# A change to a kernel

A Trainium2 kernel in Tile for eight cores. Each change is traced through the code before it is run; then its result is given, and at the end why.

## The inputs

From the reference program:

~~~python
kernel_name = 'mk_xattn_ffn_d1_seqx_r8_9e0a65'
~~~

The reference program's inputs, by name, type and shape, before any split over the cores:

~~~text
x: bfloat16 [32, 56, 256]
ctx_1024: bfloat16 [32, 1500, 128]
L0_xattn_Wq: bfloat16 [256, 256]
L0_xattn_bq: bfloat16 [256]
L0_xattn_Wk: bfloat16 [128, 256]
L0_xattn_bk: bfloat16 [256]
L0_xattn_Wv: bfloat16 [128, 256]
L0_xattn_bv: bfloat16 [256]
L0_xattn_Wkv_dca: bfloat16 [128, 512]
L0_xattn_bkv_dca: bfloat16 [512]
L0_xattn_qn_w: bfloat16 [16]
L0_xattn_qn_b: bfloat16 [16]
L0_xattn_kn_w: bfloat16 [16]
L0_xattn_kn_b: bfloat16 [16]
L0_xattn_kn_dca_w: bfloat16 [16]
L0_xattn_kn_dca_b: bfloat16 [16]
L0_xattn_Wo: bfloat16 [256, 256]
L0_xattn_bo: bfloat16 [256]
L0_ffn_Wr: bfloat16 [256, 32]
L0_ffn_Wg: bfloat16 [32, 256, 176]
L0_ffn_Wu: bfloat16 [32, 256, 176]
L0_ffn_Wd: bfloat16 [32, 176, 256]
L0_ffn_Wsg: bfloat16 [256, 704]
L0_ffn_Wsu: bfloat16 [256, 704]
L0_ffn_Wsd: bfloat16 [704, 256]
L0_ffn_Wse: bfloat16 [256, 1]
~~~

## The kernel

This version passes the check below. Parts that the changes do not touch are left out, as marked.

~~~python
import numpy as np
import contextlib
import ml_dtypes
import concourse.bass as bass
from concourse import mybir
BF = mybir.dt.bfloat16
F32 = mybir.dt.float32
AF = mybir.ActivationFunctionType
ALU = mybir.AluOpType
AX = mybir.AxisListType
ALL8 = ("core_a", "core_b", "hbm")
G8 = [list(range(8))]
def input_shard_spec():
    return {
        "L0_ffn_Wg": (ALL8, None, None),
        "L0_ffn_Wu": (ALL8, None, None),
        "L0_ffn_Wd": (ALL8, None, None),
    }
def bc(ap, axis, n):
    sh = list(ap.shape)
    sh[axis] = n
    return ap.broadcast_to(sh)
def _consts():
# ... lines 24 to 26 left out
    cols, off = {}, 0
    parts = []
    def put(name, arr):
        nonlocal off
        m = np.zeros((128, arr.shape[1]), np.float32)
        m[: arr.shape[0]] = arr
        cols[name] = (off, arr.shape[1])
        off += arr.shape[1]
        parts.append(m)
    put("ident", np.eye(128))
    blkv = np.zeros((128, 2, 32))
    for hf in range(2):
# ... lines 39 to 48 left out
    for hf in range(2):
        rep[8 * hf + p // 16, hf, p] = 1
    put("rep", rep.reshape(32, 256))
    first = off
# ... lines 53 to 59 left out
    put("iota", np.tile(np.arange(32)[None, :], (128, 1)))
# ... lines 61 to 63 left out
BOUND_SQ = 225.0
def kernel(tc, ins, outs):
    nc = tc.nc
    V, S, T, P = nc.vector, nc.scalar, nc.tensor, nc.gpsimd
    ET = mybir.EngineType
    W = {k.replace("L0_xattn_", "").replace("L0_ffn_", ""): v for k, v in ins.items()}
    out = outs[0]
    blob, cols, nfirst = _consts()
    NB = blob.shape[1]
    cst_d = nc.inline_tensor(blob, name="cblob")
    wl_np = (np.arange(8)[None, :] < np.arange(8)[:, None]).astype(ml_dtypes.bfloat16)
    wl_d = nc.inline_tensor(wl_np, name="wltab")
    with contextlib.ExitStack() as es:
        cp = es.enter_context(tc.tile_pool(name="cp", bufs=1))
        wp = es.enter_context(tc.tile_pool(name="wp", bufs=2))
        ps_s = es.enter_context(tc.tile_pool(name="ps_s", bufs=2, space=bass.MemoryType.PSUM))
        ps_z = es.enter_context(tc.tile_pool(name="ps_z", bufs=1, space=bass.MemoryType.PSUM))
        ps_w = es.enter_context(tc.tile_pool(name="ps_w", bufs=2, space=bass.MemoryType.PSUM))
        ps_b = es.enter_context(tc.tile_pool(name="ps_b", bufs=1, space=bass.MemoryType.PSUM))
        es.enter_context(tc.manual_schedule(engines={ET.PE, ET.Activation, ET.DVE, ET.SP, ET.Pool}))
        def wps(shape, dt=F32):
            return ps_w.tile(shape, dt, tag="w", name="w")
        def bps_(shape, dt=F32):
            return ps_b.tile(shape, dt, tag="b", name="b")
        def sps(shape, dt=F32):
            return ps_s.tile(shape, dt, tag="s", name="s")
        def mm(out_, lhsT, rhs, start, stop):
            T.matmul(out_, lhsT, rhs, start=start, stop=stop, skip_group_check=True)
        ctx = ins["ctx_1024"]
        xj = ins["x"][:, :, :].rearrange("(i a r) t c -> r a t i c", r=8, a=2)
        xt = cp.tile([128, 2, 256], BF, name="xt")
        C = cp.tile([128, NB], BF, name="C")
        Wq_t = cp.tile([128, 2, 256], BF, name="Wq_t")
        Wcat = cp.tile([128, 4, 256], BF, name="Wcat")
        Wo_t = cp.tile([128, 2, 256], BF, name="Wo_t")
        braw = cp.tile([128, 8], BF, name="braw")
        nvr = cp.tile([1, 4, 16], BF, name="nvr")
        nvec = cp.tile([128, 4], BF, name="nvec")
        rows = cp.tile([1, 3, 256], BF, name="rows")
        yT = cp.tile([128, 4, 1536], BF, name="yT")
        yd = cp.tile([128, 128], BF, name="yd")
        wl = cp.tile([128, 8], BF, name="wl")
        Wr_t = cp.tile([128, 2, 33], BF, name="Wr_t")
        Wsg = cp.tile([128, 2, 704], BF, name="Wsg")
        Wsu = cp.tile([128, 2, 704], BF, name="Wsu")
        Wsd = cp.tile([88, 8, 256], BF, name="Wsd")
        Wg = cp.tile([128, 4, 2, 176], BF, name="Wg")
        Wu = cp.tile([128, 4, 2, 176], BF, name="Wu")
        Wd = cp.tile([88, 4, 2, 256], BF, name="Wd")
        def cc(name, rows_=128):
            o, n = cols[name]
            return C[0:rows_, o : o + n]
        vecs = ("qn_w", "qn_b", "kn_w", "kn_dca_w")
        for i in (0, 2):
            nc.scalar.dma_start(out=nvr[:, i, :], in_=W[vecs[i]][:].unsqueeze(0))
        for i in (3, 1):
            P.dma_start(out=nvr[:, i, :], in_=W[vecs[i]][:].unsqueeze(0))
        V.memset(xt[32:64], 0.0)
        V.memset(xt[96:128], 0.0)
        nc.scalar.dma_start(out=Wcat[:, 0, :], in_=W["Wk"][:, :])
        P.dma_start(out=Wcat[:, 1, :], in_=W["Wv"][:, :])
        pid_s = nc.sync.partition_id()
        pid_a = nc.scalar.partition_id()
        def load_y(j):
            src = ctx[bass.ds(pid_s + 8 * j, 1), :, :].rearrange("a t c -> (a t) c")
            nc.sync.dma_start_transpose(out=yT[:, j, 0:1408], in_=src[0:1408, :])
            nc.sync.dma_start_transpose(out=yT[:, j, 1408:1488], in_=src[1404:1484, :])
        load_y(0)
        for a in range(2):
            nc.scalar.dma_start(out=xt[64 * a : 64 * a + 56], in_=xj[bass.ds(pid_a, 1), a].rearrange("o t i c -> (o t) i c"))
        P.dma_start(out=C[:, 0:nfirst], in_=cst_d[:, 0:nfirst])
        P.dma_start(out=Wq_t[:], in_=W["Wq"][:, :].rearrange("(k p) n -> p k n", p=128))
        P.dma_start(out=rows[:, 0, :], in_=W["bq"][:].unsqueeze(0))
        for hf, nm in ((0, "bk"), (1, "bv")):
            b2 = W[nm][:].rearrange("(h two d) -> two h d", two=2, d=16)
            nc.sync.dma_start(out=braw[:, hf : hf + 1], in_=b2[0].unsqueeze(2))
        for i in range(4):
            P.dma_start(out=nvec[:, i : i + 1], in_=bc(W[vecs[i]][:].unsqueeze(0).unsqueeze(2), 0, 8))
        load_y(1)
        S.preload_act_table_set("natural_log_exp_and_others")
        V.memset(yT[:, :, 1488:1536], 0.0)
        eps6 = cp.tile([128, 1], F32, name="eps6")
        V.memset(eps6[:], 1e-6)
        eps5 = cp.tile([128, 1], F32, name="eps5")
        V.memset(eps5[:], 1e-5)
        onesr = cp.tile([1, 128], BF, name="onesr")
        V.memset(onesr[:], 1.0)
        onesf = cp.tile([1, 128], F32, name="onesf")
        V.memset(onesf[:], 1.0)
        V.memset(yd[:], 0.0)
        pid_v = nc.vector.partition_id()
        def late_loads_1():
            nc.sync.dma_start(out=Wcat[:, 2:4, :].rearrange("p a b -> p (a b)"), in_=W["Wkv_dca"][:, :])
            for j in range(4):
                nc.sync.dma_start(out=yd[32 * j : 32 * j + 16, :], in_=ctx[bass.ds(pid_s + 8 * j, 1), 1484:1500, :].rearrange("a t c -> (a t) c"))
            nc.sync.dma_start(out=rows[:, 2, :], in_=W["bkv_dca"][0:256].unsqueeze(0))
        def late_loads_2():
            load_y(2)
            nc.sync.dma_start(out=rows[:, 1, :], in_=W["bo"][:].unsqueeze(0))
            nc.sync.dma_start(out=Wo_t[:], in_=W["Wo"][:, :].rearrange("(k p) n -> p k n", p=128))
            for hf, nm in ((0, "bk"), (1, "bv")):
                b2 = W[nm][:].rearrange("(h two d) -> two h d", two=2, d=16)
                nc.sync.dma_start(out=braw[:, 4 + hf : 5 + hf], in_=b2[1].unsqueeze(2))
            bd = W["bkv_dca"][:].rearrange("(k p) -> p k", p=128)
            nc.sync.dma_start(out=braw[:, 6:8], in_=bd[:, 2:4])
        def late_loads_3():
            load_y(3)
            nc.sync.dma_start(out=C[:, nfirst:], in_=cst_d[:, nfirst:])
            nc.sync.dma_start(out=wl[:], in_=bc(wl_d[bass.ds(pid_s, 1), :], 0, 128))
            nc.sync.dma_start(out=Wr_t[:, :, 0:32], in_=W["Wr"][:, :].rearrange("(k p) n -> p k n", p=128))
            nc.sync.dma_start(out=Wr_t[:, :, 32:33], in_=W["Wse"][:, :].rearrange("(k p) n -> p k n", p=128))
        def late_loads_4():
            for e in range(4):
                nc.sync.dma_start(out=Wg[:, e], in_=W["Wg"][e].rearrange("(k p) n -> p k n", p=128))
                nc.sync.dma_start(out=Wu[:, e], in_=W["Wu"][e].rearrange("(k p) n -> p k n", p=128))
                nc.sync.dma_start(out=Wd[:, e], in_=W["Wd"][e].rearrange("(k p) n -> p k n", p=88))
            nc.sync.dma_start(out=Wsg[:], in_=W["Wsg"][:, :].rearrange("(k p) n -> p k n", p=128))
            nc.sync.dma_start(out=Wsu[:], in_=W["Wsu"][:, :].rearrange("(k p) n -> p k n", p=128))
            nc.sync.dma_start(out=Wsd[:], in_=W["Wsd"][:, :].rearrange("(k p) n -> p k n", p=88))
        nprod = cp.tile([1, 2, 2, 16], F32, name="nprod")
        nsq = cp.tile([1, 2, 2, 16], F32, name="nsq")
        nred = cp.tile([1, 6], F32, name="nred")
        flag_i = cp.tile([1, 1], mybir.dt.int32, name="flag_i")
        qab = cp.tile([128, 2, 2, 2], F32, name="qab")
        ffc = cp.tile([128, 1], F32, name="ffc")
        V.tensor_tensor(nprod[:], bc(nvr[:, 0:2, :].unsqueeze(2), 2, 2), bc(nvr[:, 2:4, :].unsqueeze(1), 1, 2), ALU.mult)
        V.tensor_tensor(nsq[:], nprod[:], nprod[:], ALU.mult)
        V.reduce_max(nred[:, 0:2], nsq[:, 0], axis=AX.X)
        V.reduce_sum(nred[:, 2:4], nsq[:, 1], axis=AX.X)
        V.reduce_max(nred[:, 4:5], nred[:, 0:4], axis=AX.X)
        V.tensor_scalar(flag_i[:], nred[:, 4:5], BOUND_SQ, None, op0=ALU.is_ge)
        V.tensor_scalar(nred[:, 5:6], nred[:, 4:5], BOUND_SQ, None, op0=ALU.is_lt)
        WKm = cp.tile([128, 16, 16], BF, name="WKm")
        WVm = cp.tile([128, 16, 16], BF, name="WVm")
        wc4 = Wcat[:, 0:2, :].rearrange("p a (h two d) -> p (a h) two d", two=2, d=16)
        wmean = cp.tile([128, 16], F32, name="wmean")
        for hf in range(2):
            h8 = slice(8 * hf, 8 * hf + 8)
            V.reduce_sum(wmean[:, h8], wc4[:, h8, 0, :], axis=AX.X)
            V.tensor_scalar(wmean[:, h8], wmean[:, h8], 1.0 / 16, None, op0=ALU.mult)
            V.tensor_tensor(WKm[:, h8], wc4[:, h8, 0, :], bc(wmean[:, h8].unsqueeze(2), 2, 16), ALU.subtract)
        P.tensor_copy(WVm[:], wc4[:, :, 1, :])
        csc = cp.tile([128, 3], F32, name="csc")
        o = cols["scol"][0]
        V.tensor_copy(csc[:], C[:, o : o + 3])
        ident = cc("ident")
        identf = cp.tile([128, 128], F32, name="identf")
        P.tensor_copy(identf[:], ident)
        Vball = cp.tile([128, 2, 12, 16, 32], BF, name="Vball")
        Vb = [Vball[:, i] for i in range(2)]
        bT = cp.tile([128, 2], F32, name="bT")
        qmask = cp.tile([128, 2, 4, 4], F32, name="qmask")
        st = cp.tile([128, 2, 6], F32, name="qst")
        mv = cp.tile([128, 2, 2], F32, name="qmv")
        rs = cp.tile([128, 2], F32, name="qrs")
        xln = cp.tile([128, 2, 256], BF, name="xln")
        xlT = cp.tile([128, 2, 2, 128], BF, name="xlT")
        def input_ln(i, norm=True):
            V.bn_stats(st[:, i], xt[:, i, :])
            V.bn_aggr(mv[:, i], st[:, i])
            S.activation(rs[:, i : i + 1], mv[:, i, 1:2], AF.Ln, bias=eps5[:])
            S.activation(rs[:, i : i + 1], rs[:, i : i + 1], AF.Exp, scale=-0.5)
            if norm:
                V.tensor_scalar(xln[:, i, :], xt[:, i, :], mv[:, i, 0:1], rs[:, i : i + 1], op0=ALU.subtract, op1=ALU.mult)
        def bias_cols():
            bps = wps([128, 2])
            mm(bps[:], cc("cent"), braw[:, 0:2], True, True)
            V.tensor_copy(bT[:], bps[:])
        qn = cp.tile([128, 2, 16, 16], F32, name="qn")
        QB = [cp.tile([128, 2, 4, 4, 56], BF if m == 0 else F32, name="QB%d" % m) for m in range(2)]
        hmq = cp.tile([128, 2, 2, 16], F32, name="hmq")
        tqs = cp.tile([128, 2, 2, 2, 64], F32, name="tqs")
        def coefs():
            fp = bps_([128, 1])
            mm(fp[:], onesf[0:1, :], nred[0:1, 5:6], True, True)
            V.tensor_copy(ffc[:], fp[:])
            V.scalar_tensor_tensor(qab[:, 1], bc(nvec[:, 0:2].unsqueeze(2), 2, 2), 0.25, bc(nvec[:, 2:4].unsqueeze(1), 1, 2), op0=ALU.mult, op1=ALU.mult)
            V.tensor_scalar(qab[:, 0], qab[:, 1], ffc[:, 0:1], None, op0=ALU.mult)
            m4 = bc(bc(cc("m4").unsqueeze(1).unsqueeze(1), 1, 2), 2, 4)
            V.tensor_tensor(qmask[:], bc(qab[:].rearrange("p g i m -> p g (i m)").unsqueeze(3), 3, 4), m4, ALU.mult)
        def xl_transpose(J, alloc):
            tp = alloc([128, 2, 128], BF)
            for k in range(2):
                T.transpose(tp[:, k, :], xln[:, J, 128 * k : 128 * k + 128], ident)
            V.tensor_copy(xlT[:, J], tp[:])
        def head_ln_1(dst, src, mm_, n):
            V.reduce_sum(mm_[:, 0], src, axis=AX.X)
            V.tensor_scalar(mm_[:, 0], mm_[:, 0], 1.0 / 16, None, op0=ALU.mult)
            V.tensor_tensor(dst, src, bc(mm_[:, 0].unsqueeze(2), 2, 16), ALU.subtract)
            sq = wp.tile([128, n, 16], F32, tag="hsq", name="hsq", bufs=1)
            S.activation(sq[:], dst, AF.Square)
            return sq
        def head_ln_2(dst, mm_, sq):
            vv = mm_[:, 1]
            V.reduce_sum(vv, sq[:], axis=AX.X)
            S.activation(vv, vv, AF.Ln, bias=eps6[:], scale=1.0 / 16)
            S.activation(vv, vv, AF.Exp, scale=-0.5)
            V.tensor_tensor(dst, dst, bc(vv.unsqueeze(2), 2, 16), ALU.mult)
        def build_q(m, j0, nj, h4, eng, plain=0):
            J = j0 // 2
            src = tqs[:, J, :, j0 % 2 : j0 % 2 + nj, 0:56]
            eng.tensor_scalar(QB[m][:, :, j0 : j0 + nj, h4, :], src, qmask[:, plain, m, h4 : h4 + 1], qmask[:, plain, 2 + m, h4 : h4 + 1], op0=ALU.mult, op1=ALU.add)
        def q_path(J, alloc):
            qps = alloc([128, 16, 16])
            q2 = qps[:].rearrange("p a b -> p (a b)")
            for k in range(2):
                mm(q2, xlT[:, J, k, :], Wq_t[:, k, :], k == 0, False)
            mm(q2, onesr[0:1, :], rows[:, 0, :], False, True)
            sq = head_ln_1(qn[:, J], qps[:], hmq[:, J], 16)
            yield
            head_ln_2(qn[:, J], hmq[:, J], sq)
            yield
            if J:
                yield
            tq = alloc([128, 2, 128])
            for k in range(2):
                T.transpose(tq[:, k, :], qn[:, J, 8 * k : 8 * k + 8, :].rearrange("p a b -> p (a b)"), identf[:])
            S.activation(tqs[:, J].rearrange("p k a t -> p k (a t)"), tq[:], AF.Copy)
            yield
        kst = {}
        def k_alloc(j):
            kst[j] = dict(
                kc=wp.tile([128, 2, 1536], BF, tag="kc", name="kc"),
                sq=wp.tile([128, 2, 1536], BF, tag="sq", name="sq", bufs=1),
            )
        def k_unit(j, c, hf, evac, sqeng, kp=None, nt=4):
            d = kst[j]
            cs = slice(512 * c, 512 * c + 512)
            if kp is None:
                kp = wps([128, 512])[:]
            w2 = WKm[:, 8 * hf : 8 * hf + 8, :].rearrange("p a b -> p (a b)")
            m = 128 // nt
            for q in range(nt):
                mm(kp[m * q : m * q + m], w2[:, m * q : m * q + m], yT[:, j, cs], True, True)
            kc, sq = d["kc"], d["sq"]
            if evac == "v":
                V.tensor_scalar(kc[:, hf, cs], kp, bT[:, hf : hf + 1], None, op0=ALU.add)
            else:
                S.activation(kc[:, hf, cs], kp, AF.Identity, bias=bT[:, hf : hf + 1])
            if sqeng == "p":
                P.tensor_tensor(sq[:, hf, cs], kc[:, hf, cs], kc[:, hf, cs], ALU.mult)
            elif sqeng == "v":
                V.tensor_tensor(sq[:, hf, cs], kc[:, hf, cs], kc[:, hf, cs], ALU.mult)
            else:
                S.activation(sq[:, hf, cs], kp, AF.Square, bias=bT[:, hf : hf + 1])
        def k_var(j, chunks, alloc=wps):
            d = kst[j]
            o_ = cols["blkv"][0]
            vp = alloc([128, 512])
            d["vp"] = vp
            for hf in range(2):
                for n_, c in enumerate(chunks):
                    mm(vp[32 * n_ : 32 * n_ + 32, :], C[:, o_ + 32 * hf : o_ + 32 * hf + 32], d["sq"][:, hf, 512 * c : 512 * c + 512], hf == 0, hf == 1)
        def k_rstd(j, chunks):
            d = kst[j]
            lnv = wp.tile([96, 512], F32, tag="lnv", name="lnv", bufs=1)
            rstd = wp.tile([96, 512], BF, tag="rstd", name="rstd")
            d["rstd"] = rstd
            r = 32 * len(chunks)
            S.activation(lnv[0:r], d["vp"][0:r], AF.Ln, bias=eps6[0:r, :])
            S.activation(rstd[0:r], lnv[0:r], AF.Exp, scale=-0.5)
        def k_rep(j, chunks):
            d = kst[j]
            d["rep"] = wp.tile([128, 2, 1536], BF, tag="rep", name="rep", bufs=1)
            for n_, c in enumerate(chunks):
                for hf in range(2):
                    src = d["rstd"][32 * n_ + 8 * hf : 32 * n_ + 8 * hf + 8, :]
                    nc.sync.dma_start(out=d["rep"][:, hf, 512 * c : 512 * c + 512], in_=bc(src.unsqueeze(1), 1, 16))
        def kn_alloc(j):
            kst[j]["kn"] = wp.tile([128, 2, 1536], BF, tag="kn", name="kn")
        def k_mul(j, c, hf, eng):
            d = kst[j]
            if "kn" not in d:
                kn_alloc(j)
            cs = slice(512 * c, 512 * c + 512)
            eng.tensor_tensor(d["kn"][:, hf, cs], d["kc"][:, hf, cs], d["rep"][:, hf, cs], ALU.mult)
        def v_unit(j, u, eng="v", nt=4):
            vb = Vb[j % 2]
            t = 2 * u
            vp = wps([128, 2, 256])
            for i in range(2):
                m = 128 // nt
                for q in range(nt):
                    mm(vp[m * q : m * q + m, i, :], yT[:, j, 128 * (t + i) + m * q : 128 * (t + i) + m * q + m], WVm[:].rearrange("p a b -> p (a b)"), True, True)
            vv = vp[:].rearrange("p u (h d) -> p u h d", d=16)
            if t < 10:
                if eng == "v":
                    V.tensor_copy(vb[:, t : t + 2, :, 0:16], vv)
                else:
                    S.activation(vb[:, t : t + 2, :, 0:16], vv, AF.Copy)
            else:
                V.tensor_copy(vb[:, t, :, 0:16], vv[:, 0])
                V.tensor_scalar(vb[:, t + 1, :, 0:16], vv[:, 1], csc[:, 1:2], None, op0=ALU.mult)
        def vinit(i, lo, hi):
            P.memset(Vb[i][:, lo:hi, :, 16:32], 1.0)
        def vinit_last(i):
            P.tensor_copy(Vb[i][:, 11, :, 16:32], bc(bc(csc[:, 1:2].unsqueeze(2), 1, 16), 2, 16))
        stile, ptile, ztile = {}, {}, {}
        def qk(j, t, shift=None):
            s = sps([128, 2, 512])
            stile[j, t] = s
            if shift:
                for rg in range(2):
                    mm(s[:, rg, 0:448], shift[0], shift[1 + rg], True, False)
            kn = kst[j]["kn"]
            for hf in range(2):
                for rg in range(2):
                    r = slice(64 * rg, 64 * rg + 64)
                    mm(s[:, rg, 224 * hf : 224 * hf + 224], kn[r, hf, 128 * t : 128 * t + 128], QB[0][r, hf, j].rearrange("p a b -> p (a b)"), not shift, True)
        def ex(j, t):
            p = wp.tile([128, 2, 448], BF, tag="p", name="p", bufs=4)
            ptile[j, t] = p
            S.activation(p[:], stile[j, t][:, :, 0:448], AF.Exp)
        def pv(j, t):
            vb, p = Vb[j % 2], ptile[j, t]
            if t == 0:
                ztile[j] = ps_z.tile([128, 4, 56], F32, tag="z", name="z")
            z = ztile[j]
            for i in range(4):
                rg, hf = i // 2, i % 2
                for g in range(4):
                    mm(z[32 * g : 32 * g + 32, i, :], vb[:, t, hf * 8 + rg * 4 + g, :], p[:, rg, 224 * hf + 56 * g : 224 * hf + 56 * g + 56], t == 0 and i == 0, t == 11)
        vd = cp.tile([128, 16, 32], F32, name="vd")
        kd = cp.tile([128, 16, 16], F32, name="kd")
        hmd = cp.tile([128, 2, 16], F32, name="hmd")
        ydT = cp.tile([128, 128], BF, name="ydT")
        kdT = cp.tile([128, 2, 128], F32, name="kdT")
        pd = cp.tile([128, 2, 448], F32, name="pd")
        def dca_prep():
            yp_ = bps_([128, 128], BF)
            T.transpose(yp_[:], yd[:], ident)
            V.tensor_copy(ydT[:], yp_[:])
            P.memset(vd[:, :, 16:32], 1.0)
            yield
            kv = bps_([128, 2, 256])
            mm(kv[:], ydT[:], Wcat[:, 2:4, :], True, False)
            mm(kv[:, 0, :], onesr[0:1, 0:128], rows[:, 2, :], False, True)
            V.tensor_copy(vd[:, :, 0:16], kv[:, 1, :].rearrange("p (h d) -> p h d", d=16))
            sq_ = head_ln_1(kd[:], kv[:, 0, :].rearrange("p (h d) -> p h d", d=16), hmd, 16)
# ... lines 403 to 405 left out
            yield
            kt = bps_([128, 2, 128])
            for k in range(2):
                T.transpose(kt[:, k, :], kd[:, 8 * k : 8 * k + 8, :].rearrange("p a b -> p (a b)"), identf[:])
            V.tensor_copy(kdT[:], kt[:])
            yield
        def dca_qk(rg):
            sd = bps_([128, 448])
            r = slice(64 * rg, 64 * rg + 64)
            for j in range(4):
                for hf in range(2):
                    mm(sd[32 * j : 32 * j + 32, 224 * hf : 224 * hf + 224], kdT[r, hf, 32 * j : 32 * j + 32], QB[1][r, hf, j].rearrange("p a b -> p (a b)"), True, True)
            return sd
        def dca_pv(z, j):
            r = slice(32 * j, 32 * j + 16)
            for i in range(4):
                rg, hf = i // 2, i % 2
                for g in range(4):
                    mm(z[32 * g : 32 * g + 32, i, :], vd[r, hf * 8 + rg * 4 + g, :], pd[r, rg, 224 * hf + 56 * g : 224 * hf + 56 * g + 56], True, True)
        zs = cp.tile([128, 2, 4, 128], F32, name="zs")
        cxd = cp.tile([128, 2, 256], F32, name="cxd")
        x1 = cp.tile([128, 2, 256], F32, name="x1")
        def startup():
            k_alloc(0)
            kp = [sps([128, 2, 512]) for _ in range(2)]
            bias_cols()
            k_unit(0, 0, 0, "a", "a", kp[0][:, 0, :], 1)
            input_ln(0)
            k_unit(0, 0, 1, "v", "v", kp[0][:, 1, :], 1)
            coefs()
            xl_transpose(0, bps_)
            q0 = q_path(0, bps_)
            next(q0)
            k_var(0, (0,))
            k_unit(0, 1, 0, "a", "p", kp[1][:, 0, :], 1)
            next(q0)
            k_rstd(0, (0,))
            k_unit(0, 1, 1, "a", "p", kp[1][:, 1, :], 1)
            kn_alloc(0)
            rp = sps([128, 2, 512])
            o_ = cols["rep"][0]
            for hf in range(2):
                mm(rp[:, hf, :], C[0:32, o_ + 128 * hf : o_ + 128 * hf + 128], kst[0]["rstd"][0:32, :], True, True)
            next(q0)
            for hf in range(2):
                V.tensor_tensor(kst[0]["kn"][:, hf, 0:512], kst[0]["kc"][:, hf, 0:512], rp[:, hf, :], ALU.mult)
            for h4 in range(4):
                build_q(0, 0, 1, h4, V)
            qk(0, 0)
            k_unit(0, 2, 0, "v", "p", None, 1)
            k_unit(0, 2, 1, "v", "v", None, 1)
            k_var(0, (1, 2))
            k_rstd(0, (1, 2))
            k_rep(0, (1, 2))
            late_loads_1()
            vinit(0, 0, 11)
            vinit_last(0)
            v_unit(0, 0)
            v_unit(0, 1)
            for h4 in range(4):
                build_q(0, 1, 1, h4, P)
            input_ln(1, False)
            P.memset(zs[:, :, :, 56:64], 1.0)
            P.memset(zs[:, :, :, 120:128], 1.0)
        startup()
        xBf = cp.tile([128, 2, 256], F32, name="xBf")
        wlo = cp.tile([128, 8, 128], BF, name="wlo")
        wlf = cp.tile([128, 8], F32, name="wlf")
        def chain(*gs):
            for g in gs:
                yield from g
        def q1_steps():
            V.tensor_scalar(xln[:, 1, :], xt[:, 1, :], mv[:, 1, 0:1], rs[:, 1:2], op0=ALU.subtract, op1=ALU.mult)
            yield
            xl_transpose(1, bps_)
            yield
            yield from q_path(1, bps_)
            for h4 in range(4):
                build_q(0, 2, 2, h4, P)
            for h4 in range(4):
                build_q(1, 0, 2, h4, P)
            for h4 in range(4):
                build_q(1, 2, 2, h4, P)
            yield
        def normalise(zsrc, dst, alloc):
            zt = alloc([128, 4, 4, 32])
            for i in range(4):
                T.transpose(zt[:, i].rearrange("p a b -> p (a b)"), zsrc[:, i, :], identf[:])
            rd = wp.tile([128, 4, 4], F32, tag="rd", name="rd")
            V.reciprocal(rd[:], zt[:, :, :, 16])
            V.tensor_tensor(
                dst.rearrange("p (hf rg g d) -> p rg hf g d", hf=2, rg=2, g=4),
                zt[:, :, :, 0:16].rearrange("p (rg hf) g d -> p rg hf g d", rg=2),
                bc(rd[:].rearrange("p (rg hf) g -> p rg hf g", rg=2).unsqueeze(4), 4, 16),
                ALU.mult,
            )
        def dca_rest():
            for rg in range(2):
                sd = dca_qk(rg)
                S.activation(pd[:, rg, :], sd[:], AF.Exp)
                yield
            for J in range(2):
                yield from dca_out(J)
        def dca_out(J):
            for a in range(2):
                zd = bps_([128, 4, 56])
                dca_pv(zd, 2 * J + a)
                V.tensor_copy(zs[:, 1, :, 64 * a : 64 * a + 56], zd[:])
                yield
            normalise(zs[:, 1], cxd[:, J, :], bps_)
            yield
        def bias_steps():
            bvf = cp.tile([128, 2], F32, name="bvf")
            V.tensor_tensor(bvf[:], braw[:, 4:6], braw[:, 6:8], ALU.add)
            bvs = cp.tile([128, 2, 2], BF, name="bvs")
# ... lines 521 to 530 left out
        def wlo_steps():
            V.tensor_copy(wlf[:], wl[:])
            for r in range(8):
                V.scalar_tensor_tensor(wlo[:, r, :], cc("same"), wlf[:, r : r + 1], cc("cross"), op0=ALU.mult, op1=ALU.add)
                if r % 2:
                    yield
        hb = cp.tile([128, 2, 288], BF, name="hb")
        hf32 = cp.tile([128, 256], F32, name="hf32")
        hl = cp.tile([128, 256], BF, name="hl")
        hTall = cp.tile([128, 2, 2, 128], BF, name="hTall")
        hlT = cp.tile([128, 2, 128], BF, name="hlT")
        sgate = cp.tile([128, 2], F32, name="sgate")
        wfull = cp.tile([128, 32], BF, name="wfull")
        ev = cp.tile([128, 8, 288], BF, name="ev")
        CT = cp.tile([128, 8, 128], BF, name="CT")
        base = cp.tile([128, 32], BF, name="base")
        xeT = cp.tile([128, 2, 128], BF, name="xeT")
        pw = cp.tile([32, 2, 128], BF, name="pw")
        flag2 = cp.tile([1, 1], mybir.dt.int32, name="flag2")
        flag3 = cp.tile([1, 1], mybir.dt.int32, name="flag3")
        act = cp.tile([88, 2, 8, 128], BF, name="act")
        am = cp.tile([88, 2, 128], BF, name="am")
        ye = cp.tile([128, 256], BF, name="ye")
        yall = cp.tile([128, 8, 256], BF, name="yall")
        fin = cp.tile([128, 2, 256], BF, name="fin")
        fall = cp.tile([128, 2, 8, 256], BF, name="fall")
        def take_z(j):
            a = j % 2
            V.tensor_copy(zs[:, 0, :, 64 * a : 64 * a + 56], ztile[j][:])
        def post(J, alloc):
            cf = wp.tile([128, 256], F32, tag="cf", name="cf", bufs=1)
            normalise(zs[:, 0], cf[:], alloc)
            V.tensor_tensor(cf[:], cf[:], cxd[:, J, :], ALU.add)
            cs_ = wp.tile([128, 2, 256], BF, tag="cs", name="cs", bufs=1)
# ... lines 565 to 571 left out
            cT = wp.tile([128, 4, 128], BF, tag="cT", name="cT", bufs=1)
# ... lines 573 to 578 left out
            st2 = wp.tile([128, 6], F32, tag="st2", name="st2")
            mv2 = wp.tile([128, 2], F32, tag="mv2", name="mv2")
# ... lines 581 to 583 left out
            r2 = wp.tile([128, 1], F32, tag="r2", name="r2")
# ... lines 585 to 595 left out
        def gate(lcol, J, scale):
            e1 = wp.tile([128, 1], F32, tag="e1", name="e1")
            V.tensor_scalar(e1[:], lcol, -80.0, None, op0=ALU.max)
            S.activation(e1[:], e1[:], AF.Exp, scale=-1.0)
            V.tensor_scalar(e1[:], e1[:], 1.0, 1.0 / scale, op0=ALU.add, op1=ALU.mult)
            V.reciprocal(sgate[:, J : J + 1], e1[:])
        def choose(J, alloc):
# ... lines 603 to 612 left out
            lg = wp.tile([128, 33], F32, tag="lg", name="lg")
            V.tensor_copy(lg[:], lp[:])
            m8 = wp.tile([128, 8], F32, tag="m8", name="m8")
# ... lines 616 to 622 left out
            nm = wp.tile([128, 2], F32, tag="nm", name="nm")
            V.tensor_scalar(nm[:, 0:1], m8[:, 0:1], -1.0, None, op0=ALU.mult)
            e_ = wp.tile([128, 32], F32, tag="e_", name="e_")
# ... lines 626 to 635 left out
        def route(J, alloc):
            mk = ev[:, :, 256:288]
            mo = wp.tile([128, 9, 4], BF, tag="mo", name="mo")
# ... lines 639 to 641 left out
            ng = wp.tile([128, 8, 4], F32, tag="ng", name="ng")
# ... lines 643 to 653 left out
            sel = wp.tile([128, 32, 32], BF, tag="sel", name="sel", bufs=1)
# ... lines 655 to 671 left out
            if J == 0:
                bt = wp.tile([128, 32], F32, tag="bt", name="bt")
# ... lines 674 to 677 left out
                mn = wp.tile([1, 1], F32, tag="mn", name="mn")
# ... lines 679 to 682 left out
        def glu(dst, gp, up, silu):
            n = gp.shape[-1]
            th = wp.tile([88, 512], F32, tag="th", name="th", bufs=2)
            if silu:
                S.activation(th[:, 0:n], gp, AF.Silu)
            else:
                S.activation(th[:, 0:n], gp, AF.Tanh, scale=0.5)
                V.scalar_tensor_tensor(th[:, 0:n], th[:, 0:n], 1.0, gp, op0=ALU.add, op1=ALU.mult)
            V.tensor_tensor(dst, th[:, 0:n], up, ALU.mult)
        def cmat(alloc):
            exm = cc("expand", 32)
            for q in range(2):
# ... lines 695 to 697 left out
                wbs = wp.tile([128, 4, 128], F32, tag="wbs", name="wbs", bufs=1)
# ... lines 699 to 724 left out
        def combine(J, alloc):
            cpz = alloc([128, 256])
            for k in range(8):
                T.matmul(cpz[:], CT[:, k, :], yall[:, k, :], start=(k == 0), stop=(k == 7))
            V.tensor_tensor(x1[:, J, :], cpz[:], x1[:, J, :], ALU.add)
            yield
        def shared_mm(J, f0, nf, gu):
            for i, w_ in enumerate((Wsg, Wsu)):
                for f in range(nf):
                    for k in range(2):
                        mm(gu[0:88, i, 128 * f : 128 * f + 128], w_[:, k, 88 * (f0 + f) : 88 * (f0 + f) + 88], hTall[:, J, k, :], k == 0 and f == 0 and (i == 0 or nf == 4), k == 1)
        def shared_glu(J, f0, nf, gu, silu):
            glu(act[:, J, f0 : f0 + nf, :].rearrange("p a b -> p (a b)"), gu[0:88, 0, 0 : 128 * nf], gu[0:88, 1, 0 : 128 * nf], silu)
        def shared_down(J, alloc):
            sp = alloc([128, 256])
            for f in range(8):
                T.matmul(sp[:], act[:, J, f, :], Wsd[:, f, :], start=(f == 0), stop=(f == 7))
            V.scalar_tensor_tensor(fin[:, J, :], sp[:], sgate[:, J : J + 1], x1[:, J, :], op0=ALU.mult, op1=ALU.add)
        oj = out[:, :, :].rearrange("(i a r) t c -> a i t r c", r=8, a=2)
        def put_out(J):
            with tc.collective(replica_groups=G8, shared_outs=[fall[:, J]], sems=1) as cl:
                (rsem,) = cl.sems
                cl.remote_dma_broadcast_einops(fall[:, J], fin[:, J, :], remote_sem=rsem, repeat="R p f -> S p R f")
                cl.wait_inc(rsem, 16, acquire=[fall[:, J]])
            for a in range(2):
                nc.sync.dma_start(out=oj[a, J], in_=fall[64 * a : 64 * a + 56, J])
        def shared_steps(J, alloc):
            for f0 in range(0, 8, 2):
                gu = alloc([88, 2, 256])
                shared_mm(J, f0, 2, gu)
                shared_glu(J, f0, 2, gu, False)
                yield
        def slow_attention():
            kst.clear()
            ones_b = cp.tile([128, 128], BF, name="ones_b")
# ... lines 760 to 768 left out
            m_ = cp.tile([128, 4, 4], F32, name="m_")
            dm = cp.tile([128, 2, 4, 112], BF, name="dm")
            def scr():
                return wp.tile([128, 448], F32, tag="p", name="mx", bufs=4)
            def col_max(src, nj):
                tm = bps_([112, 4, 128])
                for c in range(4):
                    T.transpose(tm[:, c, :], src[:, 112 * c : 112 * c + 112], identf[:])
                if nj == 1:
                    V.reduce_max(m_[0:112, :, 0], tm[:], axis=AX.X)
                else:
                    V.reduce_max(m_[0:112], tm[:].rearrange("p c (j k) -> p c j k", j=4)[:, :, :, 0:16], axis=AX.X)
            def diag_neg(rg, j):
                for c in range(4):
                    V.tensor_scalar(dm[0:112, rg, c, :], ident[0:112, 0:112], m_[0:112, c, j : j + 1], -1.0, op0=ALU.mult, op1=ALU.mult)
                return dm[0:112, rg].rearrange("p a b -> p (a b)")
            for rg in range(2):
# ... lines 786 to 792 left out
                V.tensor_tensor(mx[:], mx[:], sh[:], ALU.add)
                S.activation(pd[:, rg, :], mx[:], AF.Exp)
            for J in range(2):
                for _ in dca_out(J):
                    pass
            for j in range(4):
                k_alloc(j)
                for c in range(3):
                    for hf in range(2):
                        k_unit(j, c, hf, "v", "v", nt=1)
                k_var(j, (0, 1, 2))
                k_rstd(j, (0, 1, 2))
                k_rep(j, (0, 1, 2))
                for c in range(3):
                    for hf in range(2):
                        k_mul(j, c, hf, V)
                for u in range(6):
                    v_unit(j, u, nt=1)
                mx2 = [scr(), scr()]
                for t in range(12):
                    qk(j, t)
                    for rg in range(2):
                        if t == 0:
                            V.tensor_copy(mx2[rg][:], stile[j, t][:, rg, 0:448])
                        else:
                            V.tensor_tensor(mx2[rg][:], mx2[rg][:], stile[j, t][:, rg, 0:448], ALU.max)
                dms = []
# ... lines 820 to 829 left out
        def run(*gs):
            for g in gs:
                for _ in g:
                    pass
        sched = {}
        def at(i, f, *a):
            sched.setdefault(i, []).append((f, a))
        for u in range(4):
            at(1 + u // 2, k_mul, 0, 1 + u // 2, u % 2, V)
        for u, i in ((2, 0), (3, 3), (4, 6), (5, 8)):
            at(i, v_unit, 0, u)
        at(1, vinit, 1, 0, 11)
        at(1, vinit_last, 1)
        units = [(c, hf) for c in range(3) for hf in range(2)]
        for j in range(1, 4):
            b0 = 12 * (j - 1)
            at(0 if j == 1 else b0 - 6, k_alloc, j)
            for u, (c, hf) in enumerate(units):
                at(u if j == 1 else b0 - 6 + 2 * u, k_unit, j, c, hf, "vvavva"[u], "p" if j > 1 else "pvpvpv"[u])
                at(b0 + 9 + 2 * u, v_unit, j, u)
                at(b0 + 10 + c, k_mul, j, c, hf, P if (c, hf) in ((1, 1), (2, 1)) else V)
            b1_ = b0 + 6
            at(b1_, k_var, j, (0, 1, 2))
            at(b1_ + 1, k_rstd, j, (0, 1, 2))
            at(b1_ + 1, k_rep, j, (0, 1, 2))
        at(0, late_loads_2)
        at(4, late_loads_3)
        at(9, late_loads_4)
        at(32, lambda: S.preload_act_table_set("exp_and_others"))
        def idle(n):
            for _ in range(n):
                yield
        b1 = chain(q1_steps(), dca_prep(), bias_steps(), wlo_steps(), dca_rest())
        b2 = chain(post(0, bps_), choose(0, bps_), shared_steps(0, bps_), route(0, bps_), cmat(bps_), experts(0, bps_), idle(3), combine(0, bps_))
        tiles = [(j, t) for j in range(4) for t in range(12)]
        for i, (j, t) in enumerate(tiles):
            ex(j, t)
            if i + 1 < 48:
                qk(*tiles[i + 1])
            if t == 0 and j:
                pv(j - 1, 11)
                take_z(j - 1)
# ... lines 872 to 876 left out
            for f, a in sched.get(i, []):
                f(*a)
            if i >= 2 and next(b1, "end") == "end" and i >= 26:
                next(b2, None)
        pv(3, 11)
        for _ in b1:
            pass
        S.preload_act_table_set("natural_log_exp_and_others")
        take_z(3)
        c1 = post(1, wps)
        for _ in c1:
            next(b2, None)
        for _ in b2:
            pass
        shared_down(0, bps_)
        put_out(0)
        lps = wps([128, 1])
        for k in range(2):
            mm(lps[:], hTall[:, 1, k, :], Wr_t[:, k, 32:33], k == 0, k == 1)
        gate(lps[:], 1, 1.0)
        S.preload_act_table_set("silu_and_others")
        gus = []
        for q in range(2):
# ... lines 900 to 931 left out
~~~

## The check

Each version is built for the chip and then run in the instruction-level simulator with its race detector on. The run must end, and the outputs must be finite and agree with the reference within bounds. A version can fail by a data race, a semaphore race, a deadlock, NaN or inf, wrong values, a read of memory that it has not written, or a refusal by the build. The simulator fills memory that was never written with NaN and refuses most reads of bytes that still belong to an earlier tile. Tile gives a tile its slot at its first write; tiles of one tag take their slots in the order in which the code first writes them, while other ready work may be reordered; a deadlock over slots is found when the kernel is built.

## Change 1, to the kernel above

~~~diff
--- before.py
+++ after.py
@@ -113,35 +113,10 @@
         def cc(name, rows_=128):
             o, n = cols[name]
             return C[0:rows_, o : o + n]
-        vecs = ("qn_w", "qn_b", "kn_w", "kn_dca_w")
-        for i in (0, 2):
-            nc.scalar.dma_start(out=nvr[:, i, :], in_=W[vecs[i]][:].unsqueeze(0))
-        for i in (3, 1):
-            P.dma_start(out=nvr[:, i, :], in_=W[vecs[i]][:].unsqueeze(0))
+        warm = cp.tile([128, 512], BF, name="warm")
+        V.memset(warm[:], 0.0)
         V.memset(xt[32:64], 0.0)
         V.memset(xt[96:128], 0.0)
-        nc.scalar.dma_start(out=Wcat[:, 0, :], in_=W["Wk"][:, :])
-        P.dma_start(out=Wcat[:, 1, :], in_=W["Wv"][:, :])
-        pid_s = nc.sync.partition_id()
-        pid_a = nc.scalar.partition_id()
-        def load_y(j):
-            src = ctx[bass.ds(pid_s + 8 * j, 1), :, :].rearrange("a t c -> (a t) c")
-            nc.sync.dma_start_transpose(out=yT[:, j, 0:1408], in_=src[0:1408, :])
-            nc.sync.dma_start_transpose(out=yT[:, j, 1408:1488], in_=src[1404:1484, :])
-        load_y(0)
-        for a in range(2):
-            nc.scalar.dma_start(out=xt[64 * a : 64 * a + 56], in_=xj[bass.ds(pid_a, 1), a].rearrange("o t i c -> (o t) i c"))
-        P.dma_start(out=C[:, 0:nfirst], in_=cst_d[:, 0:nfirst])
-        P.dma_start(out=Wq_t[:], in_=W["Wq"][:, :].rearrange("(k p) n -> p k n", p=128))
-        P.dma_start(out=rows[:, 0, :], in_=W["bq"][:].unsqueeze(0))
-        for hf, nm in ((0, "bk"), (1, "bv")):
-            b2 = W[nm][:].rearrange("(h two d) -> two h d", two=2, d=16)
-            nc.sync.dma_start(out=braw[:, hf : hf + 1], in_=b2[0].unsqueeze(2))
-        for i in range(4):
-            P.dma_start(out=nvec[:, i : i + 1], in_=bc(W[vecs[i]][:].unsqueeze(0).unsqueeze(2), 0, 8))
-        load_y(1)
-        S.preload_act_table_set("natural_log_exp_and_others")
-        V.memset(yT[:, :, 1488:1536], 0.0)
         eps6 = cp.tile([128, 1], F32, name="eps6")
         V.memset(eps6[:], 1e-6)
         eps5 = cp.tile([128, 1], F32, name="eps5")
@@ -150,8 +125,39 @@
         V.memset(onesr[:], 1.0)
         onesf = cp.tile([1, 128], F32, name="onesf")
         V.memset(onesf[:], 1.0)
+        V.memset(yT[:, :, 1488:1536], 0.0)
         V.memset(yd[:], 0.0)
+        Vball = cp.tile([128, 2, 12, 16, 32], BF, name="Vball")
+        Vb = [Vball[:, i] for i in range(2)]
+        V.memset(Vb[0][:, 0:11, :, 16:32], 1.0)
+        pid_s = nc.sync.partition_id()
+        pid_a = nc.scalar.partition_id()
+        P.dma_start(out=Wcat[:, 0, :], in_=W["Wk"][:, :])
+        P.dma_start(out=Wcat[:, 1, :], in_=W["Wv"][:, :])
+        for a in range(2):
+            nc.scalar.dma_start(out=xt[64 * a : 64 * a + 56], in_=xj[bass.ds(pid_a, 1), a].rearrange("o t i c -> (o t) i c"))
+        def load_y(j):
+            src = ctx[bass.ds(pid_s + 8 * j, 1), :, :].rearrange("a t c -> (a t) c")
+            nc.sync.dma_start_transpose(out=yT[:, j, 0:1408], in_=src[0:1408, :])
+            nc.sync.dma_start_transpose(out=yT[:, j, 1408:1488], in_=src[1404:1484, :])
+        load_y(0)
+        for hf, nm in ((0, "bk"), (1, "bv")):
+            b2 = W[nm][:].rearrange("(h two d) -> two h d", two=2, d=16)
+            nc.scalar.dma_start(out=braw[:, hf : hf + 1], in_=b2[0].unsqueeze(2))
+        S.preload_act_table_set("natural_log_exp_and_others")
+        P.dma_start(out=C[:, 0:nfirst], in_=cst_d[:, 0:nfirst])
+        P.dma_start(out=Wq_t[:], in_=W["Wq"][:, :].rearrange("(k p) n -> p k n", p=128))
+        P.dma_start(out=rows[:, 0, :], in_=W["bq"][:].unsqueeze(0))
+        vecs = ("qn_w", "qn_b", "kn_w", "kn_dca_w")
+        for i in range(4):
+            P.dma_start(out=nvr[:, i, :], in_=W[vecs[i]][:].unsqueeze(0))
+        for i in range(4):
+            nc.sync.dma_start(out=nvec[:, i : i + 1], in_=bc(W[vecs[i]][:].unsqueeze(0).unsqueeze(2), 0, 8))
+        load_y(1)
         pid_v = nc.vector.partition_id()
+        wps_ = ps_w.tile([128, 512], F32, tag="w", name="w")
+        for _ in range(10):
+            mm(wps_[:], warm[:, 0:128], warm[:], True, True)
         def late_loads_1():
             nc.sync.dma_start(out=Wcat[:, 2:4, :].rearrange("p a b -> p (a b)"), in_=W["Wkv_dca"][:, :])
             for j in range(4):
@@ -186,31 +192,18 @@
         flag_i = cp.tile([1, 1], mybir.dt.int32, name="flag_i")
         qab = cp.tile([128, 2, 2, 2], F32, name="qab")
         ffc = cp.tile([128, 1], F32, name="ffc")
-        V.tensor_tensor(nprod[:], bc(nvr[:, 0:2, :].unsqueeze(2), 2, 2), bc(nvr[:, 2:4, :].unsqueeze(1), 1, 2), ALU.mult)
-        V.tensor_tensor(nsq[:], nprod[:], nprod[:], ALU.mult)
-        V.reduce_max(nred[:, 0:2], nsq[:, 0], axis=AX.X)
-        V.reduce_sum(nred[:, 2:4], nsq[:, 1], axis=AX.X)
-        V.reduce_max(nred[:, 4:5], nred[:, 0:4], axis=AX.X)
-        V.tensor_scalar(flag_i[:], nred[:, 4:5], BOUND_SQ, None, op0=ALU.is_ge)
-        V.tensor_scalar(nred[:, 5:6], nred[:, 4:5], BOUND_SQ, None, op0=ALU.is_lt)
         WKm = cp.tile([128, 16, 16], BF, name="WKm")
         WVm = cp.tile([128, 16, 16], BF, name="WVm")
         wc4 = Wcat[:, 0:2, :].rearrange("p a (h two d) -> p (a h) two d", two=2, d=16)
         wmean = cp.tile([128, 16], F32, name="wmean")
-        for hf in range(2):
+        def wk_prep(hf):
             h8 = slice(8 * hf, 8 * hf + 8)
             V.reduce_sum(wmean[:, h8], wc4[:, h8, 0, :], axis=AX.X)
             V.tensor_scalar(wmean[:, h8], wmean[:, h8], 1.0 / 16, None, op0=ALU.mult)
             V.tensor_tensor(WKm[:, h8], wc4[:, h8, 0, :], bc(wmean[:, h8].unsqueeze(2), 2, 16), ALU.subtract)
-        P.tensor_copy(WVm[:], wc4[:, :, 1, :])
         csc = cp.tile([128, 3], F32, name="csc")
-        o = cols["scol"][0]
-        V.tensor_copy(csc[:], C[:, o : o + 3])
         ident = cc("ident")
         identf = cp.tile([128, 128], F32, name="identf")
-        P.tensor_copy(identf[:], ident)
-        Vball = cp.tile([128, 2, 12, 16, 32], BF, name="Vball")
-        Vb = [Vball[:, i] for i in range(2)]
         bT = cp.tile([128, 2], F32, name="bT")
         qmask = cp.tile([128, 2, 4, 4], F32, name="qmask")
         st = cp.tile([128, 2, 6], F32, name="qst")
@@ -234,6 +227,13 @@
         hmq = cp.tile([128, 2, 2, 16], F32, name="hmq")
         tqs = cp.tile([128, 2, 2, 2, 64], F32, name="tqs")
         def coefs():
+            V.tensor_tensor(nprod[:], bc(nvr[:, 0:2, :].unsqueeze(2), 2, 2), bc(nvr[:, 2:4, :].unsqueeze(1), 1, 2), ALU.mult)
+            V.tensor_tensor(nsq[:], nprod[:], nprod[:], ALU.mult)
+            V.reduce_max(nred[:, 0:2], nsq[:, 0], axis=AX.X)
+            V.reduce_sum(nred[:, 2:4], nsq[:, 1], axis=AX.X)
+            V.reduce_max(nred[:, 4:5], nred[:, 0:4], axis=AX.X)
+            V.tensor_scalar(flag_i[:], nred[:, 4:5], BOUND_SQ, None, op0=ALU.is_ge)
+            V.tensor_scalar(nred[:, 5:6], nred[:, 4:5], BOUND_SQ, None, op0=ALU.is_lt)
             fp = bps_([128, 1])
             mm(fp[:], onesf[0:1, :], nred[0:1, 5:6], True, True)
             V.tensor_copy(ffc[:], fp[:])
@@ -263,7 +263,7 @@
             J = j0 // 2
             src = tqs[:, J, :, j0 % 2 : j0 % 2 + nj, 0:56]
             eng.tensor_scalar(QB[m][:, :, j0 : j0 + nj, h4, :], src, qmask[:, plain, m, h4 : h4 + 1], qmask[:, plain, 2 + m, h4 : h4 + 1], op0=ALU.mult, op1=ALU.add)
-        def q_path(J, alloc):
+        def q_path(J, alloc, first=False):
             qps = alloc([128, 16, 16])
             q2 = qps[:].rearrange("p a b -> p (a b)")
             for k in range(2):
@@ -278,6 +278,13 @@
             tq = alloc([128, 2, 128])
             for k in range(2):
                 T.transpose(tq[:, k, :], qn[:, J, 8 * k : 8 * k + 8, :].rearrange("p a b -> p (a b)"), identf[:])
+            if J == 0 and first:
+                for h4 in range(4):
+                    src, w_, b_ = tq[:, :, 0:56], qmask[:, 0, 0, h4 : h4 + 1], qmask[:, 0, 2, h4 : h4 + 1]
+                    if h4 % 2:
+                        S.activation(QB[0][:, :, 0, h4, :], src, AF.Identity, bias=b_, scale=w_)
+                    else:
+                        V.tensor_scalar(QB[0][:, :, 0, h4, :], src, w_, b_, op0=ALU.mult, op1=ALU.add)
             S.activation(tqs[:, J].rearrange("p k a t -> p k (a t)"), tq[:], AF.Copy)
             yield
         kst = {}
@@ -287,14 +294,18 @@
                 sq=wp.tile([128, 2, 1536], BF, tag="sq", name="sq", bufs=1),
             )
         def k_unit(j, c, hf, evac, sqeng, kp=None, nt=4):
-            d = kst[j]
-            cs = slice(512 * c, 512 * c + 512)
             if kp is None:
                 kp = wps([128, 512])[:]
+            k_mm(j, c, hf, kp, nt)
+            k_post(j, c, hf, evac, sqeng, kp)
+        def k_mm(j, c, hf, kp, nt=1):
             w2 = WKm[:, 8 * hf : 8 * hf + 8, :].rearrange("p a b -> p (a b)")
             m = 128 // nt
             for q in range(nt):
-                mm(kp[m * q : m * q + m], w2[:, m * q : m * q + m], yT[:, j, cs], True, True)
+                mm(kp[m * q : m * q + m], w2[:, m * q : m * q + m], yT[:, j, 512 * c : 512 * c + 512], True, True)
+        def k_post(j, c, hf, evac, sqeng, kp):
+            d = kst[j]
+            cs = slice(512 * c, 512 * c + 512)
             kc, sq = d["kc"], d["sq"]
             if evac == "v":
                 V.tensor_scalar(kc[:, hf, cs], kp, bT[:, hf : hf + 1], None, op0=ALU.add)
@@ -428,43 +439,46 @@
         def startup():
             k_alloc(0)
             kp = [sps([128, 2, 512]) for _ in range(2)]
+            wk_prep(0)
+            V.bn_stats(st[:, 0], xt[:, 0, :])
+            V.bn_aggr(mv[:, 0], st[:, 0])
+            wk_prep(1)
+            P.tensor_copy(identf[:], ident)
+            S.activation(rs[:, 0:1], mv[:, 0, 1:2], AF.Ln, bias=eps5[:])
+            S.activation(rs[:, 0:1], rs[:, 0:1], AF.Exp, scale=-0.5)
+            V.tensor_scalar(xln[:, 0, :], xt[:, 0, :], mv[:, 0, 0:1], rs[:, 0:1], op0=ALU.subtract, op1=ALU.mult)
+            k_mm(0, 0, 0, kp[0][:, 0, :])
+            k_mm(0, 0, 1, kp[0][:, 1, :])
             bias_cols()
-            k_unit(0, 0, 0, "a", "a", kp[0][:, 0, :], 1)
-            input_ln(0)
-            k_unit(0, 0, 1, "v", "v", kp[0][:, 1, :], 1)
-            coefs()
             xl_transpose(0, bps_)
-            q0 = q_path(0, bps_)
+            k_post(0, 0, 0, "a", "a", kp[0][:, 0, :])
+            q0 = q_path(0, bps_, True)
+            k_post(0, 0, 1, "v", "v", kp[0][:, 1, :])
             next(q0)
             k_var(0, (0,))
-            k_unit(0, 1, 0, "a", "p", kp[1][:, 0, :], 1)
+            k_mm(0, 1, 0, kp[1][:, 0, :])
+            k_mm(0, 1, 1, kp[1][:, 1, :])
             next(q0)
             k_rstd(0, (0,))
-            k_unit(0, 1, 1, "a", "p", kp[1][:, 1, :], 1)
+            coefs()
             kn_alloc(0)
             rp = sps([128, 2, 512])
             o_ = cols["rep"][0]
             for hf in range(2):
                 mm(rp[:, hf, :], C[0:32, o_ + 128 * hf : o_ + 128 * hf + 128], kst[0]["rstd"][0:32, :], True, True)
-            next(q0)
+            k_post(0, 1, 0, "a", "p", kp[1][:, 0, :])
             for hf in range(2):
                 V.tensor_tensor(kst[0]["kn"][:, hf, 0:512], kst[0]["kc"][:, hf, 0:512], rp[:, hf, :], ALU.mult)
-            for h4 in range(4):
-                build_q(0, 0, 1, h4, V)
+            next(q0)
+            k_post(0, 1, 1, "v", "p", kp[1][:, 1, :])
             qk(0, 0)
-            k_unit(0, 2, 0, "v", "p", None, 1)
+            k_unit(0, 2, 0, "a", "p", None, 1)
             k_unit(0, 2, 1, "v", "v", None, 1)
-            k_var(0, (1, 2))
-            k_rstd(0, (1, 2))
-            k_rep(0, (1, 2))
-            late_loads_1()
-            vinit(0, 0, 11)
-            vinit_last(0)
-            v_unit(0, 0)
-            v_unit(0, 1)
+            P.tensor_copy(WVm[:], wc4[:, :, 1, :])
+            V.tensor_copy(csc[:], C[:, cols["scol"][0] : cols["scol"][0] + 3])
             for h4 in range(4):
                 build_q(0, 1, 1, h4, P)
-            input_ln(1, False)
+            vinit_last(0)
             P.memset(zs[:, :, :, 56:64], 1.0)
             P.memset(zs[:, :, :, 120:128], 1.0)
         startup()
@@ -834,12 +848,19 @@
         sched = {}
         def at(i, f, *a):
             sched.setdefault(i, []).append((f, a))
+        at(0, k_var, 0, (1, 2))
+        at(0, v_unit, 0, 0)
+        at(0, input_ln, 1, False)
+        at(1, k_rstd, 0, (1, 2))
+        at(1, k_rep, 0, (1, 2))
+        at(1, late_loads_1)
+        at(1, v_unit, 0, 1)
         for u in range(4):
-            at(1 + u // 2, k_mul, 0, 1 + u // 2, u % 2, V)
-        for u, i in ((2, 0), (3, 3), (4, 6), (5, 8)):
+            at(3 + u // 2, k_mul, 0, 1 + u // 2, u % 2, V)
+        for u, i in ((2, 2), (3, 5), (4, 7), (5, 9)):
             at(i, v_unit, 0, u)
-        at(1, vinit, 1, 0, 11)
-        at(1, vinit_last, 1)
+        at(2, vinit, 1, 0, 11)
+        at(2, vinit_last, 1)
         units = [(c, hf) for c in range(3) for hf in range(2)]
         for j in range(1, 4):
             b0 = 12 * (j - 1)
@@ -852,8 +873,8 @@
             at(b1_, k_var, j, (0, 1, 2))
             at(b1_ + 1, k_rstd, j, (0, 1, 2))
             at(b1_ + 1, k_rep, j, (0, 1, 2))
-        at(0, late_loads_2)
-        at(4, late_loads_3)
+        at(2, late_loads_2)
+        at(5, late_loads_3)
         at(9, late_loads_4)
         at(32, lambda: S.preload_act_table_set("exp_and_others"))
         def idle(n):
~~~

### Trace

1. The hunks, in the diff's order.
   - Preamble: new tile `warm` (1 KiB per partition), DMAs moved between queues, `Vball` created earlier with a V memset of its ones columns, ten warm matmuls into a tag "w" PSUM tile.
   - The norm-product block moves into `coefs`. `wk_prep(hf)` becomes a function. The copies to `WVm`, `csc` and `identf` move into `startup`.
   - `q_path` gains `first`, building `QB[0][:, :, 0]` straight from PSUM tile `tq`.
   - `k_unit` splits into `k_mm` and `k_post`.
   - `startup` is reordered over tags "s", "w" and "b". `k_var`, `k_rstd`, `k_rep` for chunks 1 and 2, `late_loads_1`, `v_unit(0, 0..1)` and `input_ln(1, False)` leave it.
   - Schedule: those calls go to iterations 0 and 1. `k_mul` for j=0 moves from iterations 1, 2 to 3, 4. The remaining `v_unit` calls, `vinit`, `late_loads_2` and `late_loads_3` shift.

2. Preamble. `warm` is zeroed in full before `mm(wps_[:], warm[:, 0:128], warm[:], True, True)`. The output is 512 fp32, one bank, and K=M=128 is legal. Nobody reads the result, so the slot is free after the tenth matmul. Are the ones columns of `Vb[0]` still complete? `V.memset(Vb[0][:, 0:11, :, 16:32], 1.0)` covers tiles 0 to 10 and `vinit_last(0)` covers tile 11, after `csc` is copied. They are complete. Both transposing loads stay on SP, so no second transpose stream appears.

3. Moved constants. `identf` is written before the third `next(q0)`, whose transposes read it. `WVm` is written at the end of `startup`, and its first reader, `v_unit(0, 0)`, is at iteration 0. `nred[:, 5:6]` is written inside `coefs` ahead of its matmul. `qmask` is written by `coefs` before the third `next(q0)` reads it. `bT` is written by `bias_cols()` before the first `k_post`. All have writers in time.

4. `q_path` with `first`. Two ScalarE and two VectorE operations read `tq[:, :, 0:56]`, [128,2,56], and write the equally shaped `QB[0][:, :, 0, h4, :]`. The four h4 slices are all written before `qk(0, 0)`.

5. Tag "s", two slots. `kp[0]`, `kp[1]`, `rp`, then the `qk(0, 0)` tile. `rp` needs `kp[0]` released: its readers, `k_post(0, 0, 0)` and `k_post(0, 0, 1)`, stand earlier. The `qk(0, 0)` tile needs `rp` or `kp[1]` released: the readers of both, the `kn` multiplies and both `k_post(0, 1, *)` calls, stand before `qk(0, 0)`. Tag "b" has one slot: the transpose, `qps`, `fp`, `tq`. Each is read out before the next is written. No cycle.

6. Tag "w" at iteration 0: does it deadlock? `k_var(0, (1, 2))` takes one slot, `v_unit(0, 0)` the other, and `k_unit(1, 0, 0)` wants a third before `k_rstd` at iteration 1 reads the first. Even if the third must have the first slot, PE waits for ScalarE's Ln. ScalarE's work before that Ln is `ex(0, 0)`, `input_ln(1, False)` and `ex(0, 1)`. `ex(0, 1)` needs `qk(0, 1)`, which is issued before the waiting matmul. `input_ln` needs V operations placed before the `k_unit` evacuation. ScalarE therefore arrives and PE resumes.

7. The same pattern at iterations 6 and 7: `k_var(1)`, `k_unit(2, 0, 0)`, then `v_unit(0, 4)` ahead of `k_rstd(1)`. ScalarE needs `ex(0, 7)`, fed by `qk(0, 7)` issued at iteration 6. The printed lines show no cycle here either.

8. Tag "sq", one slot. The first write of j=1's `sq` is in `k_unit(1, 0, 0)` at iteration 0. The last reader of j=0's is `k_var(0, (1, 2))`, registered first at iteration 0. It closes by list order.

9. Delayed `k_mul`: is `kn` for j=0 written before `qk` reads it? `startup` writes only `kst[0]["kn"][:, hf, 0:512]`, chunk 0. The loop body runs `ex(j, t)`, then `qk(*tiles[i + 1])`, and only afterwards `for f, a in sched.get(i, [])`. The first trips:
   - i=0 issues `qk(0, 1)`, columns 128 to 255.
   - i=1 issues `qk(0, 2)`, columns 256 to 383.
   - i=2 issues `qk(0, 3)`, columns 384 to 511, still chunk 0.
   - i=3 issues `qk(0, 4)`, columns 512 to 639, the start of chunk 1.

   `at(3 + u // 2, k_mul, 0, 1 + u // 2, u % 2, V)` gives u=0,1 (chunk 1) at iteration 3 and u=2,3 (chunk 2) at iteration 4. The chunk 1 writes therefore stand after `qk(0, 4)` in the code.

10. Could scheduling or a dependency repair that order? Tile tracks dependencies from program order, so the later `k_mul` gets a write-after-read edge on `qk(0, 4)`. The read has no earlier writer of columns 512 to 639 to wait for. PE is also listed in `tc.manual_schedule`. In the old code the two calls for chunk 1 sat at iteration 1, two trips before the read. Chunk 2 at iteration 4 is in time, since `qk(0, 8)` is issued at iteration 7. For j=1, `k_mul` starts at iteration 10 and `qk(1, 0)` is issued at 11, so only j=0 is off by one trip.

11. What do those bytes hold? `kn_alloc(0)` takes the first tile of tag "kn", and no earlier statement writes columns 512 to 639 in either `hf`. `qk(0, 4)` takes `kn[r, hf, 512 : 640]` as its stationary operand for every r and hf. This is a read of SBUF that the kernel has not written. The simulator has NaN there, which would go on into the scores and `ex(0, 4)`.

12. Remaining places. `k_rep(0, (1, 2))` at iteration 1 precedes `k_mul` at 3. `late_loads_1` at 1 precedes `dca_prep`, as `b1` starts at iteration 2. `load_y(2)` at 2 precedes `k_unit(2, ...)` at 6. No further fault shows.

13. Weighing. The slot questions close. The one fault is certain on every schedule: `qk(0, 4)` at iteration 3 reads chunk 1 of `kn` before its `k_mul` in the same iteration. The forecast is a failure by a read of never-written memory; if reported by its effect, it would appear as NaN.

Verdict before the run: it reads memory that it has not written, or goes out of bounds (chance of passing: 4 in 100).

### Result

The version read memory that it had not written, or went out of bounds.

~~~text
concourse.bass_interp.WorkerFailure: Worker process crashed during simulation: 1 (exit code 1), 2 (exit code 1), 3 (exit code 1), 4 (exit code 1), 5 (exit code 1), 6 (exit code 1), 7 (exit code 1), 8 (exit code 1)
Worker 1 raised RuntimeError: Attempt to read data for sbuf tensor kn_284 (id: 68) accessed memory that's uninitialized
(The other workers' errors are in this exception's `raised`, and on stderr.)
~~~

## Trying a fix

Steps 9 to 11 found this fault. The message's `kn_284`, uninitialized, is the j=0 `kn` tile: `qk(0, 4)` at iteration 3 precedes the chunk 1 `k_mul` set by `at(3 + u // 2, ...)`. Iteration 2 suffices, after `k_rep` at 1; the other `kn` uses keep their order.

~~~diff
--- before.py
+++ after.py
@@ -857,5 +857,5 @@
         at(1, v_unit, 0, 1)
         for u in range(4):
-            at(3 + u // 2, k_mul, 0, 1 + u // 2, u % 2, V)
+            at(2 + u // 2, k_mul, 0, 1 + u // 2, u % 2, V)
         for u, i in ((2, 2), (3, 5), (4, 7), (5, 9)):
             at(i, v_unit, 0, u)
~~~

Chunk 1 of `kn` is now written in iteration 2, before `qk(0, 4)` in iteration 3, and chunk 2 in iteration 3, before `qk(0, 8)` in iteration 7. `k_rep` at iteration 1 still precedes both. No tile or slot is added, and VectorE waits only on work listed earlier. The remaining risk is a second fault hidden behind the first, such as a tag "w" slot cycle or a `v_unit` placed too late for the left-out `pv` lines; neither looks likely. Chance of passing: 88 in 100.

The patched version passed the check.

The run confirms that registering the chunk 1 `k_mul` at iteration 2 closes the read, and that no second fault stood behind it in the check; the patched version was not run on a chip. The patch cures the fault. It gives up one of the two trips of delay for both chunks, though chunk 2 could have stayed at iteration 4. No other printed place needs mending.

## Why change 1 failed

Deciding rule, from the loop body, which issues `qk(*tiles[i + 1])` ahead of the scheduled calls: a `k_mul` for chunk c of j=0 must be registered at iteration 4c-2 or earlier, because tile 4c is read at iteration 4c-1. The limits are 2 and 6. Before the change the calls stood at iterations 1 and 2, within both limits.

A chip would be affected too: the scores of that tile would be computed from stale SBUF bytes (not run).

The trace in hindsight. Steps 9 to 11 decided it and hold. The effect named in step 11 did not show: the simulator refused the read itself, so no NaN went on into the scores and `ex(0, 4)`. Step 10's "only j=0 is off by one trip" agrees with the code: the j=1 multiplies run at 10, 11 and 12, and the first reads of their chunks are issued at 11, 15 and 19.

The slot orders of steps 5 to 8 are unchanged in the patched version. Its pass shows that they neither refuse the build nor deadlock in the simulator. No step of the finding rested on left-out lines.

To carry over. When a software-pipelined schedule delays a producer, compare its iteration with the iteration that issues the first read of each chunk, and note whether the loop body issues that read before or after the scheduled calls.
